# A change to a kernel

A Trainium2 kernel in raw Bass. Each change is traced through the code before it is run; then its result is given, and at the end why.

## The inputs

From the reference program:

~~~python
kernel_name = 'mk_gnn_resnorm_d1_gnn_r8_cd21a1'
_drawn_inputs = setup_inputs
def setup_inputs(seed: int=0):
    np.random.seed(seed)
    _w = jnp.asarray
    def _rec_inputs():
        import jax
        import jax.numpy as jnp
        _gk = jax.random.key(seed)
        x = -0.000202 + 1 * jax.random.normal(jax.random.fold_in(_gk, 1), (6250, 128), jnp.float32)
        _s = jax.random.randint(jax.random.fold_in(_gk, 2), (100000,), 0, 6250, jnp.int32)
        _d = jax.random.randint(jax.random.fold_in(_gk, 3), (100000,), 0, 6250, jnp.int32)
        _loop = jnp.arange(6250, dtype=jnp.int32)
        src = jnp.concatenate([_s, _d, _loop])
        dst = jnp.concatenate([_d, _s, _loop])
        _o = jnp.argsort(dst, stable=True)
        src = src[_o]
        dst = dst[_o]
        edge_attr_128 = 2.93046e-05 + 1.00006 * jax.random.normal(jax.random.fold_in(_gk, 11), (206250, 128), jnp.float32)
        return (x, src, dst, edge_attr_128)
    x, src, dst, edge_attr_128 = _rec_inputs()
    def _L0_gnn_setup():
        import jax, jax.numpy as jnp
        import numpy as np
        N_NODES = 6250
        N_EDGES = 80000
        D_NODE = 128
        D_EDGE = 128
        IN_NF = D_NODE + D_EDGE
        H_NF = 256
        OUT_NF = 128
        key = jax.random.key(seed)
        k1, k2, k3, k4, k5, k6, k7 = jax.random.split(key, 7)
        node_feats = jax.random.normal(k1, (N_NODES, D_NODE), dtype=jnp.float32)
        edge_index = jax.random.randint(k2, (2, N_EDGES), 0, N_NODES, dtype=jnp.int64)
        edge_attr = jax.random.normal(k3, (N_EDGES, D_EDGE), dtype=jnp.float32)
        s1 = 1.0 / np.sqrt(IN_NF)
        s2 = 1.0 / np.sqrt(H_NF)
        W1 = jax.random.uniform(k4, (IN_NF, H_NF), jnp.float32, -s1, s1)
        b1 = jax.random.uniform(k5, (H_NF,), jnp.float32, -s1, s1)
        W2 = jax.random.uniform(k6, (H_NF, OUT_NF), jnp.float32, -s2, s2)
        b2 = jax.random.uniform(k7, (OUT_NF,), jnp.float32, -s2, s2)
        return {'node_feats': node_feats, 'edge_index': edge_index, 'edge_attr': edge_attr, 'W1': W1, 'b1': b1, 'W2': W2, 'b2': b2}
    _L0_gnn_all = _L0_gnn_setup()
    _L0_gnn_in = {k: v for k, v in _L0_gnn_all.items() if k in ('W1', 'b1', 'W2', 'b2')}
    del _L0_gnn_all
    return {'x': x, 'src': src, 'dst': dst, 'edge_attr_128': edge_attr_128, 'L0_gnn_W1': _L0_gnn_in['W1'], 'L0_gnn_b1': _L0_gnn_in['b1'], 'L0_gnn_W2': _L0_gnn_in['W2'], 'L0_gnn_b2': _L0_gnn_in['b2']}
def setup_inputs(seed=0):
    import zlib
    import numpy as np
    out = dict(_drawn_inputs(seed))
    spreads = {}
    factors = {'L0_gnn_b1': 4.203}
    for name, (base, spread) in spreads.items():
        noise = np.random.default_rng([zlib.crc32(name.encode()), seed]).standard_normal(out[name].shape)
        drawn = base * np.exp(spread * noise) if base else spread * noise
        out[name] = jnp.asarray(drawn.astype(out[name].dtype))
    for name, factor in factors.items():
        out[name] = (out[name] * factor).astype(out[name].dtype)
    return out
~~~

## The kernel

This version passes the check below. Parts that the changes do not touch are left out, as marked.

~~~python
import concourse.bass as bass
from concourse import mybir
from contextlib import ExitStack
def kernel_body(nc, x, src, edge_attr, w1, b1, w2, b2, out):
    f32, i32, bf16, f16 = mybir.dt.float32, mybir.dt.int32, mybir.dt.bfloat16, mybir.dt.float16
    u16, u8 = mybir.dt.uint16, mybir.dt.uint8
    ALU = mybir.AluOpType
    ACT = mybir.ActivationFunctionType
    AX = mybir.AxisListType
    P = 128
    NODES, D = x.shape
    EDGES = edge_attr.shape[0]
    HID = w1.shape[1]
    EPS = 1e-5
    DMA = 16
    T = 3
    C = 4
    NB = 42
    W = 149
    S = C * P
    assert NB * W >= NODES and (T * P + NB * (C - 1)) // C < P
    FULL = EDGES // P
    assert FULL % T == 0
    REST = EDGES - P * FULL
    G = FULL // T + 1
    COLS = G * T
    PAD = NB * W
    DW = D + 1
    RW = C * DW
    Y = 324
    BATCH = 36
    PART = 12
    BC = BATCH * T
    RAW = G - Y
    TILES = RAW * T
    PARTS = ((0, 492), (492, TILES))
    PIECES = ((0, 0, 156), (0, 156, 492), (1, 492, TILES))
    PW = max(c1 - c0 for _, c0, c1 in PIECES)
    MAIN = (Y - 1) * T
    BATCHES = -(-Y // BATCH)
    GP = BATCHES * BATCH
    PLACES = [min((s + 1) * BATCH, Y) * S for s in range(BATCHES)] + [Y * S + PARTS[k][1] * P for k in range(2)]
    SEGS = len(PLACES)
    BLOCKS = PLACES[-1] // S + NB
    AFTER = [max(0, -(-(n - NB * (S - 1)) // S)) for n in PLACES[:-1]] + [BLOCKS]
    ENDS = [n // S for n in PLACES[:-1]] + [BLOCKS]
    UNUSED = -(-PLACES[-1] // S)
    LISTS = [(n, min(n + 512, BLOCKS)) for n in range(0, BLOCKS, 512)]
    WINDOWS = [(0, BLOCKS)] + [(AFTER[j - 1], ENDS[j]) for j in range(1, SEGS)]
    WINDOW_AT = [sum(b - a for a, b in WINDOWS[:j]) for j in range(SEGS + 1)]
    BLOCK_FROM = 86
    AHEAD = 4
    EARLY = Y - BLOCK_FROM
    LG = 2
    LSLOTS = 4
    RSLOTS = 4
    SORTS = 3
    BSLOTS = 12
    BLKS = 7
    BANKS = 4
    LR = 2
    RLOADS = 4
    LT = LR * T
    RGROUPS = LR * RLOADS
    LOADS_R = TILES // LT
    LOADS_A = PARTS[0][1] // LT
    assert TILES % LT == 0 and PARTS[0][1] % LT == 0
    RAW_FROM = 16
    PIECE_FROM = (0, 20, 140)
    NT = NODES // P
    NREST = NODES - P * NT
    QT = 4
    CHUNKS = NT // QT + 1
    SLOTS = 6
    assert NT % QT == 0 and D == P and HID == 2 * P
    BIG = 12582912.0
    X_AT = 6
    LIST_AT = 2
    CLEAR_AT = 14
    def groups_of(s):
        return min(BATCH, Y - s * BATCH)
    def parts_of(s):
        return [(c, min(PART, groups_of(s) - c)) for c in range(0, groups_of(s), PART)]
    def tiles_of(c):
        return 1 if c == CHUNKS - 1 else QT
    def tiles_after(g):
        slow, fast = max(0, min(g, BLOCK_FROM) - RAW_FROM + 1), max(0, g - BLOCK_FROM)
        return min((12 * slow + 17 * fast) // 10, TILES)
    def after_group(n):
        return next((g for g in range(Y) if tiles_after(g) > n), Y)
    def free_at(j):
        if j < RLOADS:
            return -1
        n = (j - RLOADS + 1) * LT - 1
        return min(after_group(n) + 5, Y)
# ... lines 96 to 100 left out
    bounce = nc.dram_tensor("bounce", ((BLOCKS + NB) * P, RW), f32, kind="Internal").ap()
    bounce_v = bounce.rearrange("(n p) c -> p n c", p=P)
    bounce_e = bounce.rearrange("r (k c) -> (r k) c", c=DW)
    chunk_start = nc.dram_tensor("chunk_start", (BATCHES, NB, BATCH), f16, kind="Internal").ap()
    ZB = 8
    zero_pieces = [(n, min(ZB, BLOCKS - n)) for n in range(UNUSED, BLOCKS, ZB)]
    with ExitStack() as ctx:
        ctx.enter_context(nc.allow_non_contiguous_dma(reason="b1 as a column, chunk starts"))
        def sb(name, shape, dt):
            return ctx.enter_context(nc.sbuf_tensor(name, shape, dt))
        def pb(name, banks=1):
            return ctx.enter_context(nc.psum_tensor(name, [P, 512 * banks], f32))
        def sem(name):
            return ctx.enter_context(nc.semaphore(name))
        ACC = PAD + W
        RING_W = BSLOTS * COLS // 2
        ARENA = max(RING_W, (NT + 1) * D + ACC)
        arena = sb("arena", [P, ARENA], f32)
        ring = arena[:, 0:RING_W].bitcast(f16).rearrange("p (s c) -> p s c", c=COLS)
# ... lines 120 to 124 left out
        q16 = sb("q16", [P, COLS], f16)
# ... lines 126 to 150 left out
        raw_cnt = sb("raw_cnt", [P, 2, NB], f32)
# ... lines 152 to 154 left out
        TABLES = (NT + 1) * D
# ... lines 156 to 158 left out
        LIST_W = WINDOW_AT[-1] + WINDOW_AT[-1] % 2
# ... lines 160 to 163 left out
        c_neg = sb("c_neg", [NB, Y], f32)
# ... lines 165 to 180 left out
        last_i, last_neg = sb("last_i", [NB, 1], i32), sb("last_neg", [NB, 1], f32)
        spare_f = sb("spare_f", [NB, 1], f32)
        marks = sb("marks", [NB + 1, Y, 2], bf16)
        step = sb("step", [NB + 1, 4, P], bf16)
        block_at = sb("block_at", [1, BLOCKS], i32)
        block_row = sb("block_row", [1, BLOCKS], i32)
        zero_row = sb("zero_row", [1, NB], i32)
# ... lines 188 to 193 left out
        before = sb("before", [P, G], f16)
# ... lines 195 to 197 left out
        row_iota = sb("row_iota", [NB, P], bf16)
# ... lines 199 to 209 left out
        bias = sb("bias", [1, D], f32)
# ... lines 211 to 225 left out
        def p_block(n):
            if n < EARLY:
                return (p_raw, p_y)[n % 2][:, 0:W]
            i = (n - EARLY) % BANKS
            return p_sort[i // 2][:, i % 2 * 512:i % 2 * 512 + W]
# ... lines 231 to 272 left out
        base_ready = sem("base_ready")
        raw_key_ready = sem("raw_key_ready")
        raw_counted = sem("raw_counted")
        raw_cnt_ready = sem("raw_cnt_ready")
        raw_total_done = sem("raw_total_done")
        end_ready = sem("end_ready")
        end_done = sem("end_done")
# ... lines 280 to 290 left out
        product_ready = sem("product_ready")
# ... lines 292 to 295 left out
        marked = sem("marked")
# ... lines 297 to 325 left out
        LOADS = -(-(Y - 1) // LG)
        def load_of(g):
            return g // LG
        def tile_of(g):
            return data_rest[:, :, :] if g == Y - 1 else data[:, g % (LSLOTS * LG), :, :]
        def upper(g, k):
            return p_last[:, g % 2 * DW:(g % 2 + 1) * DW] if k == C - 1 else p_sort[g % 2][:, k * DW:(k + 1) * DW]
        def lower(g, k):
            return p_sort[g % 2][:, 512 + k * D:512 + (k + 1) * D]
        def p_mark(s):
            return p_rank if s else p_y
        def landed_before(g):
            return landed[g % RSLOTS], DMA * (g // RSLOTS)
# ... lines 339 to 351 left out
            def load_data(i):
                n = min(LG, Y - 1 - i * LG)
                at = i % LSLOTS
                if i >= LSLOTS:
                    sp.wait_ge(sorted_, (i - LSLOTS + 1) * LG)
                sp.dma_start(data[:, at * LG:at * LG + n, :, 0:D],
                             edges_v[:, i * LG * T:(i * LG + n) * T, :].rearrange("p (g t) f -> p g t f", t=T)
                             ).then_inc(data_loaded[at], DMA)
            def load_raw(j):
                at = j % RLOADS
                if j >= RLOADS:
                    sp.wait_ge(raw_landed[at], DMA * LT * (j // RLOADS))
                sp.dma_start(raw[:, at * LR:(at + 1) * LR, :, 0:D],
                             edges_v[:, MAIN + j * LT:MAIN + (j + 1) * LT, :].rearrange("p (g t) f -> p g t f", t=T)
                             ).then_inc(raw_loaded[at], DMA)
            def load_starts(s):
                if s >= 2:
                    sp.wait_ge(ranks_done, sum(len(parts_of(r)) for r in range(s - 1)))
                sp.dma_start(starts[:, s % 2, :, :].rearrange("p b g -> p (b g)"),
                             chunk_start[s:s + 1, :, :].rearrange("s b g -> s (b g)").to_broadcast([P, NB * BATCH])
                             ).then_inc(starts_loaded[s % 2], DMA)
# ... lines 373 to 462 left out
            def write_raw(n):
                j = n // LT
                at = j % RLOADS
                if n % LT == 0:
                    pool.wait_ge(raw_loaded[at], DMA * (j // RLOADS + 1))
                    pool.wait_ge(raw_key_ready, j + 1)
                for i, (_, c0, _) in enumerate(PIECES):
                    if n == c0:
                        pool.wait_ge(raw_placed, i + 1)
                pool.indirect_dma_start(
                    out=bounce_e[:, :], out_offset=bass.IndirectOffsetOnAxis(ap=raw_at[:, n:n + 1], axis=0),
                    in_=raw[:, n // T % RGROUPS, n % T, :], in_offset=None).then_inc(raw_landed[at], DMA)
# ... lines 475 to 493 left out
        def _(act):
# ... lines 495 to 499 left out
            nc.scalar.copy(wab[:, :, :], p_y[:, 0:2 * D].rearrange("p (b c) -> p b c", c=D))
            nc.scalar.copy(bias[:, :], p_y[0:1, 2 * D:3 * D]).then_inc(wab_ready, 1)
            def write_keys(i):
                n = min(LG, Y - 1 - i * LG)
                at = i % LSLOTS
                if i >= LSLOTS:
                    act.wait_ge(sorted_, (i - LSLOTS + 1) * LG)
                nc.scalar.copy(data[:, at * LG:at * LG + n, :, D:DW],
                               key_f[:, i * LG * T:(i * LG + n) * T].rearrange("p (g t o) -> p g t o", t=T, o=1)
                               ).then_inc(key_ready, 1)
            def write_raw_keys(j):
                at = j % RLOADS
                if j >= RLOADS:
                    act.wait_ge(raw_landed[at], DMA * LT * (j // RLOADS))
                nc.scalar.copy(raw[:, at * LR:(at + 1) * LR, :, D:DW],
                               key_f[:, Y * T + j * LT:Y * T + (j + 1) * LT].rearrange("p (g t o) -> p g t o", t=T, o=1)
                               ).then_inc(raw_key_ready, 1)
            def take_ranks(s, c, count):
                c0, n = parts_of(s)[c]
                act.wait_ge(ranks_done, count + 1)
                if s:
                    act.wait_ge(product_ready, count + 1 - len(parts_of(s - 1)))
                nc.scalar.copy(
                    ranks[:, :, c0 * T:(c0 + n) * T].rearrange("p b (g t) -> p b g t", t=T),
                    p_rank[:, 0:NB * n].rearrange("p (b g) -> p b g", g=n).unsqueeze(3).to_broadcast(
                        [P, NB, n, T])).then_inc(ranks_ready, 1)
            def make_step(g):
                if g >= 4:
                    act.wait_ge(marked, g - 3)
                nc.scalar.activation(step[0:NB, g % 4, :], row_iota[:, :], ACT.Sign, bias=c_neg[:, g:g + 1]
                                     ).then_inc(step_ready, 1)
            def take_byte1(g):
                if g == Y - 1:
                    act.wait_ge(rest_loaded, DMA)
                else:
                    i = load_of(g)
                    act.wait_ge(data_loaded[i % LSLOTS], DMA * (i // LSLOTS + 1))
                if g >= SORTS:
                    act.wait_ge(sorted_, g - SORTS + 1)
                nc.scalar.activation(byte1[:, g % SORTS, :, :], tile_of(g)[:, :, 0:D].bitcast(u8)[:, :, 1::4], ACT.Copy,
                                     scale=256.0).then_inc(byte1_ready, 1)
            for b in range(NB):
                act.wait_ge(hot_ready, b + 1)
                for k, (c0, c1) in enumerate(PARTS):
                    here = ring[:, b % BSLOTS, Y * T + c0:Y * T + c1]
                    last = nc.scalar.activation(here, here, ACT.Copy, accum_out=raw_cnt[:, k, b:b + 1])
                last.then_inc(raw_counted, 1)
            act.wait_ge(nodes_ready, 1)
            act.wait_ge(rest_filled, 1)
            nc.scalar.copy(data_rest[:, :, D:DW], key_f[:, (Y - 1) * T:Y * T].unsqueeze(2))
            for i in range(LSLOTS - 1):
                write_keys(i)
            for j in range(RLOADS):
                write_raw_keys(j)
            act.wait_ge(c4_ready, 1)
            act.wait_ge(step_filled, 1)
            for g in range(4):
                make_step(g)
            act.wait_ge(rows_cleared, 1)
            take_byte1(0)
            take_byte1(1)
            count = 0
            for c in range(len(parts_of(0))):
                take_ranks(0, c, count)
                count += 1
                for g in range(4 + c * 12, min(16 + c * 12, BATCH)):
                    make_step(g)
            for g in range(Y):
                s, i = divmod(g, BATCH)
                if g % LG == 0 and load_of(g) + LSLOTS - 1 < LOADS:
                    write_keys(load_of(g) + LSLOTS - 1)
                if g + 2 < Y:
                    take_byte1(g + 2)
                act.wait_ge(sorted_, g + 1)
                if g >= RSLOTS:
                    act.wait_ge(*landed_before(g))
                to = rows[:, g % RSLOTS, :]
                nc.scalar.copy(to[:, (C - 1) * DW:RW].bitcast(bf16)[:, 1::2], upper(g, C - 1)).then_inc(last_taken, 1)
# ... lines 578 to 581 left out
                for j in range(RLOADS, LOADS_R):
                    if free_time[j] == g:
                        write_raw_keys(j)
                if s + 1 < BATCHES:
                    for j in (2 * i, 2 * i + 1):
                        if j < groups_of(s + 1):
                            make_step((s + 1) * BATCH + j)
                    if i in (24, 27, 30) and (i - 24) // 3 < len(parts_of(s + 1)):
                        take_ranks(s + 1, (i - 24) // 3, count)
                        count += 1
                n = g - X_AT
                if 0 <= n - 1 < NT + 1:
                    act.wait_ge(y_done, n)
                    nc.scalar.copy(y0[:, n - 1, :], p_y[:, P:2 * P]).then_inc(y0_ready, 1)
                if 0 <= n < NT + 1:
                    act.wait_ge(x_t_done, n + 1)
                    nc.scalar.copy(x_t[:, :], p_y[:, 0:P]).then_inc(x_t_ready, 1)
            for j in range(RLOADS, LOADS_R):
                if free_time[j] == Y:
                    at = j % RLOADS
                    write_raw_keys(j)
                    act.dma_start(raw[:, at * LR:(at + 1) * LR, :, 0:D],
                                  edges_v[:, MAIN + j * LT:MAIN + (j + 1) * LT, :].rearrange(
                                      "p (g t) f -> p g t f", t=T)).then_inc(raw_loaded[at], DMA)
            def root(s, n, count):
                act.wait_ge(moments_ready, count + 1)
                nc.scalar.activation(std[:, s, 0:n], mv[:, s, 0:n, 1], ACT.Sqrt, bias=eps[:, :]
                                     ).then_inc(std_ready, 1)
            def normalise(c, s, n, tile):
                act.wait_ge(scale_ready, c + 1)
                for t in range(n):
                    last = nc.scalar.activation(y0[:, tile + t, :], z_tiles[:, s, t, :], ACT.Identity,
                                                bias=shift[:, s, t:t + 1], scale=rstd[:, s, t:t + 1])
                last.then_inc(result_ready, 1)
            def store_chunk(c):
                act.wait_ge(result_ready, c + 1)
                act.dma_start(out_v[:, c * QT:(c + 1) * QT, :], y0[:, c * QT:(c + 1) * QT, :]
                              ).then_inc(stored, DMA)
# ... lines 620 to 630 left out
        def _(dve):
# ... lines 632 to 636 left out
            nc.vector.memset(adjust[:, :], 0.0)
            nc.vector.memset(step[:, :, :], 1.0).then_inc(step_filled, 1)
            nc.vector.memset(node_f[:, MAIN:Y * T], float(PAD)).then_inc(node_step, 1)
            dve.wait_ge(src_loaded, 3 * DMA)
            nc.vector.tensor_copy(node_f[:, 0:MAIN], src_i[:, 0:MAIN])
# ... lines 642 to 646 left out
            dve.wait_ge(node_step, 3)
            nc.vector.tensor_scalar(quot, quot, BIG, None, ALU.add).then_inc(node_step, 1)
            dve.wait_ge(node_step, 4)
            nc.vector.tensor_scalar(q16[:, :], quot, BIG, None, ALU.subtract).then_inc(node_step, 1)
            dve.wait_ge(node_step, 5)
            for b in range(NB):
                if b >= BSLOTS:
                    dve.wait_ge(hot_counted, b - BSLOTS + 1)
                    dve.wait_ge(raw_counted, b - BSLOTS + 1)
                nc.vector.tensor_scalar(ring[:, b % BSLOTS, :], q16[:, :], float(b), None, ALU.is_equal
                                        ).then_inc(hot_ready, 1)
                if b == BSLOTS - 1:
                    nc.vector.scalar_tensor_tensor(key_f[:, :], q16[:, :], -float(W), node_f, ALU.mult, ALU.add
                                                   ).then_inc(nodes_ready, 1)
                    q_t = q16[:, :].rearrange("p (g t) -> p g t", t=T)
# ... lines 662 to 675 left out
            dve.wait_ge(wab_ready, 1)
            nc.vector.tensor_tensor(wab[:, 0, :], wab[:, 0, :], ident[:, :], ALU.add).then_inc(wab_fixed, 1)
            dve.wait_ge(raw_counted, NB)
            nc.vector.tensor_copy(raw_cnt16[:, :, :], raw_cnt[:, :, :]).then_inc(raw_cnt_ready, 1)
            dve.wait_ge(hot_counted, NB)
            nc.vector.tensor_scalar(cnt, p_sort[0][0:NB, 0:Y], 1.0 / C, (C - 1.0) / C - 0.5 + 0.5 / C,
                                    ALU.mult, ALU.add).then_inc(table_step, 1)
            dve.wait_ge(table_step, 1)
            nc.vector.tensor_scalar(cnt, cnt, BIG, None, ALU.add).then_inc(table_step, 1)
            dve.wait_ge(table_step, 2)
            nc.vector.tensor_scalar(n16[:, :], cnt, BIG, None, ALU.subtract).then_inc(n_ready, 1)
            dve.wait_ge(c_done, 1)
            p_c = p_sort[1][0:NB, 0:Y]
            nc.vector.tensor_scalar(c_neg[:, :], p_c, -1.0, 0.5, ALU.mult, ALU.add)
            nc.vector.tensor_scalar(c4[:, 0:Y], p_c, float(C), None, ALU.mult).then_inc(c4_ready, 1)
            dve.wait_ge(n_ready, 1)
            nc.vector.tensor_tensor(u_f, p_c, n16[:, :], ALU.add).then_inc(table_step, 1)
            dve.wait_ge(table_step, 3)
            dve.wait_ge(node_step, 8)
            nc.vector.tensor_scalar(u_f, u_f, float(P), last_neg[:, :], ALU.subtract, ALU.mult).then_inc(table_step, 1)
            dve.wait_ge(table_step, 4)
            nc.vector.tensor_tensor(n16[:, :], n16[:, :], u_f, ALU.add).then_inc(n_fixed, 1)
# ... lines 698 to 772 left out
            def compare_list():
                nc.vector.tensor_tensor_scan(last_k[:, :], before[0:NB, P:P + SEGS], totals[:, :], 0.0, ALU.mult, ALU.add
                                             ).then_inc(table_step, 1)
                dve.wait_ge(table_step, 23)
                nc.vector.tensor_tensor(last_k[:, :], last_k[:, :], totals[:, :], ALU.subtract).then_inc(table_step, 1)
                dve.wait_ge(table_step, 24)
                nc.vector.tensor_tensor(first_k[:, :], first_k[:, :], last_k[:, :], ALU.add).then_inc(table_step, 1)
                dve.wait_ge(table_step, 25)
                nc.vector.tensor_tensor(last_k[:, :], first_k[:, :], wide[:, :], ALU.add)
                nc.vector.tensor_tensor(shift_c[:, :], upto[:, :], wide[:, :], ALU.subtract).then_inc(table_step, 1)
                dve.wait_ge(table_step, 26)
                nc.vector.tensor_tensor(shift_c[:, :], shift_c[:, :], first_k[:, :], ALU.subtract).then_inc(table_step, 1)
                dve.wait_ge(table_step, 27)
                nc.vector.tensor_scalar(shift16[:, :], shift_c[:, :], begin, None, ALU.add).then_inc(table_step, 1)
            def compare_segment(j):
                p0, p1 = WINDOWS[j]
                here = slice(WINDOW_AT[j], WINDOW_AT[j + 1])
                nc.vector.tensor_scalar(beyond[:, here], block_iota[:, p0:p1], last_k[:, j:j + 1], None, ALU.is_ge
                                        ).then_inc(table_step, 1)
                dve.wait_ge(table_step, 29 + j)
                nc.vector.scalar_tensor_tensor(reached[:, here], block_iota[:, p0:p1], first_k[:, j:j + 1],
                                               beyond[:, here], ALU.is_ge, ALU.subtract).then_inc(reached_ready, 1)
            def take_list(i):
                p0, p1 = LISTS[i // 2]
                dve.wait_ge(reached_done, i + 1)
                if i % 2 == 0:
                    nc.vector.scalar_tensor_tensor(block_row[:, p0:p1], p_raw[0:1, 0:p1 - p0], float(P),
                                                   block_iota_p[0:1, p0:p1], ALU.mult, ALU.add).then_inc(blocks_ready, 1)
                else:
                    nc.vector.tensor_scalar(block_at[:, p0:p1], p_raw[0:1, 0:p1 - p0], float(W), None, ALU.mult
                                            ).then_inc(blocks_ready, 1)
            def make_bucket(s, b):
                n = groups_of(s) * T
                if s and b == 0:
                    dve.wait_ge(ranks_done, sum(len(parts_of(r)) for r in range(s)))
                return nc.vector.tensor_scalar(buckets[:, b, 0:n], q16[:, s * BC:s * BC + n], float(b), None,
                                               ALU.is_equal)
            def place_rows(s):
                n = groups_of(s)
                dve.wait_ge(marked, s * BATCH + n)
                halves = p_mark(s)[:, 0:2 * n].rearrange("p (g h) -> p g h", h=2)
                nc.vector.tensor_scalar(both[:, 0:n], halves[:, :, 0], row_2[:, :], None, ALU.add).then_inc(both_ready, 1)
                dve.wait_ge(both_ready, 2 * s + 1)
                nc.vector.tensor_tensor(both[:, 0:n], both[:, 0:n], halves[:, :, 1], ALU.add).then_inc(both_ready, 1)
                dve.wait_ge(both_ready, 2 * s + 2)
                nc.vector.tensor_scalar(row_at[:, s * BATCH:s * BATCH + n], both[:, 0:n], 0.5, None, ALU.mult
                                        ).then_inc(rows_placed, 1)
            def multiply(s, c, count):
                c0, n = parts_of(s)[c]
                dve.wait_ge(ranks_ready, count + 1)
                here = slice(c0 * T, (c0 + n) * T)
                nc.vector.tensor_tensor(product[:, :, here], buckets[:, :, here], ranks[:, :, here], ALU.mult
                                        ).then_inc(product_ready, 1)
            def halve(s, c, count):
                c0, n = parts_of(s)[c]
                dve.wait_ge(product_ready, count + 1)
                nc.vector.tensor_tensor(halved[:, :, 0:n * T], product[:, 0:NB // 2, c0 * T:(c0 + n) * T],
                                        product[:, NB // 2:NB, c0 * T:(c0 + n) * T], ALU.add).then_inc(halved_ready, 1)
            def add_up(s, c, count):
                c0, n = parts_of(s)[c]
                at = s * BC + c0 * T
                dve.wait_ge(halved_ready, count + 1)
                nc.vector.tensor_reduce(slot_f[:, at:at + n * T], halved[:, :, 0:n * T].rearrange("p b c -> p c b"),
                                        AX.X, ALU.add).then_inc(summed, 1)
            def finish_slots(s, c, count):
                c0, n = parts_of(s)[c]
                at = s * BC + c0 * T
                dve.wait_ge(summed, count + 1)
                nc.vector.tensor_tensor(slot_f[:, at:at + n * T], slot_f[:, at:at + n * T], adjust[:, at:at + n * T],
                                        ALU.add).then_inc(slots_ready, 1)
            def rank_raw(i, j):
                k, c0, c1 = PIECES[i]
                n = c1 - c0
                if 0 <= j - 2:
                    b = j - 2
                    dve.wait_ge(raw_scanned, i * NB + b + 1)
                    if i == 0:
                        nc.vector.tensor_copy(raw_end[:, b:b + 1], raw_scan[:, b % 2, n - 1:n])
                    nc.vector.copy_predicated(raw_place[:, c0:c1], raw_hot[:, b % 3, 0:n].bitcast(u16),
                                              raw_scan[:, b % 2, 0:n]).then_inc(raw_copied, 1)
                if 0 <= j - 1 < NB:
                    b = j - 1
                    dve.wait_ge(raw_hot_ready, i * NB + b + 1)
                    begin_at = raw_end[:, b:b + 1] if i == 1 else raw_base[:, k, b:b + 1]
                    nc.vector.tensor_tensor_scan(raw_scan[:, b % 2, 0:n], before[:, P:P + n], raw_hot[:, b % 3, 0:n],
                                                 begin_at, ALU.mult, ALU.add).then_inc(raw_scanned, 1)
                if j < NB:
                    nc.vector.tensor_scalar(raw_hot[:, j % 3, 0:n], q16[:, Y * T + c0:Y * T + c1], float(j), None,
                                            ALU.is_equal).then_inc(raw_hot_ready, 1)
                if j == NB + 1:
                    dve.wait_ge(raw_copied, (i + 1) * NB)
                    nc.vector.tensor_copy(raw_at[:, c0:c1], raw_place[:, c0:c1]).then_inc(raw_placed, 1)
# ... lines 865 to 871 left out
            def begin_group(g):
                if g == Y - 1:
                    dve.wait_ge(rest_loaded, DMA)
                else:
                    i = load_of(g)
                    dve.wait_ge(data_loaded[i % LSLOTS], DMA * (i // LSLOTS + 1))
                if g >= SORTS:
                    dve.wait_ge(sorted_, g - SORTS + 1)
            def take_byte0(g):
                nc.vector.tensor_copy(byte0[:, g % SORTS, :, :], tile_of(g)[:, :, 0:D].bitcast(u8)[:, :, 0::4]
                                      ).then_inc(byte0_ready, 1)
            def make_place(g):
                if g % PART == 0:
                    dve.wait_ge(slots_ready, g // PART + 1)
                for t in range(T):
                    nc.vector.tensor_scalar(place[:, g % SORTS, t, :], slot_iota[:, :, :].rearrange("p k r -> p (k r)"),
                                            slot_f[:, g * T + t:g * T + t + 1], None, ALU.is_equal)
            def make_onehot(n):
                dve.wait_ge(block_loaded[n % BLKS], DMA * (n // BLKS + 1))
                if n >= 2:
                    dve.wait_ge(block_done, n - 1)
                keys = blk[:, n % BLKS, :].rearrange("p (k c) -> p k c", c=DW)[:, :, D:DW]
                nc.vector.tensor_tensor(onehot[:, n % 2, :, :], node_iota[:, :].unsqueeze(1).to_broadcast([P, C, W]),
                                        keys.to_broadcast([P, C, W]), ALU.is_equal).then_inc(onehot_ready, 1)
            def add_block(n):
                at = dve.value_load(block_at[0:1, n:n + 1], min_val=0, max_val=PAD)
                dve.wait_ge(block_done, n + 1)
                if n:
                    dve.wait_ge(block_added, n)
                here = acc[:, bass.ds(at, W)]
                nc.vector.tensor_tensor(here, here, p_block(n), ALU.add).then_inc(block_added, 1)
            def sum_block(n):
                make_onehot(n)
                if n >= 2:
                    add_block(n - 2)
            count = 1
            for g in range(Y):
                s, i = divmod(g, BATCH)
                begin_group(g)
                make_place(g)
                take_byte0(g)
                if g == 0:
                    place_rows(0)
                if g == LIST_AT:
                    compare_list()
                if g == LIST_AT + 1:
                    for j in range(SEGS):
                        compare_segment(j)
                if 0 <= g - LIST_AT - 3 < 2 * len(LISTS):
                    take_list(g - LIST_AT - 3)
                if g in (1, 2):
                    multiply(0, g, count)
                    halve(0, g, count)
                    add_up(0, g, count)
                    finish_slots(0, g, count)
                    count += 1
                if s + 1 < BATCHES:
                    b0, many = (3 * (i - 3), 3) if s == 0 else (2 * i, 2)
                    if 0 <= b0 < NB:
                        for b in range(b0, b0 + many):
                            last = make_bucket(s + 1, b)
                        if b == NB - 1:
                            last.then_inc(bucket_ready, 1)
                    if i == 20:
                        place_rows(s + 1)
                    c, kind = divmod(i - 25, 3)
                    if 0 <= c < len(parts_of(s + 1)):
                        if kind == 0:
                            multiply(s + 1, c, count)
                        elif kind == 1:
                            halve(s + 1, c, count)
                            add_up(s + 1, c, count)
                        else:
                            finish_slots(s + 1, c, count)
                            count += 1
                for j in range(3 * g, 3 * g + 3):
                    if j < NB + 2:
                        rank_raw(0, j)
                for piece in (1, 2):
# ... lines 951 to 975 left out
            def scales(c, s, n):
                dve.wait_ge(std_ready, c + 1)
                nc.vector.reciprocal(rstd[:, s, 0:n], std[:, s, 0:n]).then_inc(rstd_ready, 1)
                dve.wait_ge(rstd_ready, c + 1)
                nc.vector.scalar_tensor_tensor(shift[:, s, 0:n], mv[:, s, 0:n, 0], -1.0, rstd[:, s, 0:n],
                                               ALU.mult, ALU.mult).then_inc(scale_ready, 1)
# ... lines 982 to 988 left out
        def _(pe):
# ... lines 990 to 1053 left out
            def mark(g):
                pe.wait_ge(step_ready, g + 1)
                s = g // BATCH
                if g % BATCH == 0 and g:
                    pe.wait_ge(ranks_ready, sum(len(parts_of(r)) for r in range(s)))
                nc.tensor.matmul(p_mark(s)[:, g % BATCH * 2:(g % BATCH + 1) * 2], lhsT=step[:, g % 4, :],
                                 rhs=marks[:, g, :], start=True, stop=True).then_inc(marked, 1)
            def rank(s, c, count):
                c0, n = parts_of(s)[c]
                if c == 0:
                    pe.wait_ge(bucket_ready, s + 1)
                    pe.wait_ge(starts_loaded[s % 2], DMA * (s // 2 + 1))
                if c == 0 and s:
                    pe.wait_ge(both_ready, 2 * s + 2)
                if count >= 1:
                    pe.wait_ge(ranks_ready, count)
                to = p_rank[:, 0:NB * n].rearrange("p (b g) -> p b g", g=n)
                hot = buckets[:, :, c0 * T:(c0 + n) * T].rearrange("p b (g t) -> p b g t", t=T)
                for t in range(T):
                    nc.tensor.matmul(to, lhsT=before[:, 0:P], rhs=hot[:, :, :, t], start=(t == 0), stop=False)
                nc.tensor.matmul(to, lhsT=ident16[:, :], rhs=starts[:, s % 2, :, c0:c0 + n], start=False, stop=True
                                 ).then_inc(ranks_done, 1)
            pe.wait_ge(marks_ready, 1)
            count = 0
            rank(0, 0, 0)
            count += 1
            for g in range(12):
                mark(g)
            for c in range(1, len(parts_of(0))):
                rank(0, c, count)
                count += 1
                for g in range(c * 12, c * 12 + 12):
                    mark(g)
            def make_list(i):
                p0, p1 = LISTS[i // 2]
                pe.wait_ge(reached_ready, SEGS)
                pe.wait_ge(base_ready, 1)
                if i:
                    pe.wait_ge(blocks_ready, i)
                inside = [(j, max(p0, a), min(p1, b)) for j, (a, b) in enumerate(WINDOWS) if max(p0, a) < min(p1, b)]
                for j, a, b in inside:
                    at = WINDOW_AT[j] - WINDOWS[j][0]
                    last = nc.tensor.matmul(p_raw[0:1, a - p0:b - p0], lhsT=name16[:, :] if i % 2 else shift16[:, j:j + 1],
                                            rhs=reached[:, at + a:at + b], start=(j == 0), stop=(j == inside[-1][0]))
                last.then_inc(reached_done, 1)
            def sum_block(n):
                pe.wait_ge(block_loaded[n % BLKS], DMA * (n // BLKS + 1))
                free = n - 2 if n < EARLY else n - BANKS if n >= EARLY + BANKS else -1
                if free >= 0:
                    pe.wait_ge(block_added, free + 1)
                pe.wait_ge(onehot_ready, n + 1)
                for k in range(C):
                    last = nc.tensor.matmul(p_block(n), lhsT=blk[:, n % BLKS, k * DW:k * DW + D],
                                            rhs=onehot[:, n % 2, k, :], start=(k == 0), stop=(k == C - 1))
                last.then_inc(block_done, 1)
            def sort(g):
                if g == Y - 1:
                    pe.wait_ge(nodes_ready, 1)
                else:
                    pe.wait_ge(key_ready, load_of(g) + 1)
                if g >= 2:
                    pe.wait_ge(rows_ready, g - 1)
                pe.wait_ge(byte1_ready, g + 1)
                pe.wait_ge(byte0_ready, g + 1)
                tile = tile_of(g)
                for k in range(C):
                    if k == C - 1 and g:
                        pe.wait_ge(last_taken, g)
                    for t in range(T):
                        lhsT = place[:, g % SORTS, t, k * P:(k + 1) * P]
                        nc.tensor.matmul(upper(g, k), lhsT=lhsT, rhs=tile[:, t, :].bitcast(bf16)[:, 1::2],
                                         start=(t == 0), stop=(t == T - 1))
                        nc.tensor.matmul(lower(g, k), lhsT=lhsT, rhs=byte1[:, g % SORTS, t, :],
                                         start=(t == 0), stop=False)
                        last = nc.tensor.matmul(lower(g, k), lhsT=lhsT, rhs=byte0[:, g % SORTS, t, :],
                                                start=False, stop=(t == T - 1))
                last.then_inc(sorted_, 1)
            for g in range(Y):
                s, i = divmod(g, BATCH)
                sort(g)
                if 0 <= g - LIST_AT - 2 < 2 * len(LISTS):
                    make_list(g - LIST_AT - 2)
                if s + 1 < BATCHES:
                    for j in (2 * i - 2, 2 * i - 1):
                        if 0 <= j < groups_of(s + 1):
                            mark((s + 1) * BATCH + j)
                    if i in (21, 24, 27) and (i - 21) // 3 < len(parts_of(s + 1)):
                        rank(s + 1, (i - 21) // 3, count)
                        count += 1
                n = g - X_AT
                if 0 <= n < NT + 1:
# ... lines 1145 to 1148 left out
                    if n:
                        pe.wait_ge(x_t_ready, n)
                    nc.tensor.transpose(p_y[:, 0:P], y0[:, n, :], ident[:, :]).then_inc(x_t_done, 1)
                if 0 <= n - 1 < NT + 1:
                    m = n - 1
# ... lines 1154 to 1159 left out
                if g == BLOCK_FROM:
                    pe.wait_ge(y0_ready, NT + 1)
                    pe.wait_ge(blocks_ready, 2 * len(LISTS))
                if g >= BLOCK_FROM:
                    sum_block(g - BLOCK_FROM)
# ... lines 1165 to 1177 left out
_INS = ['x', 'src', 'edge_attr_128', 'L0_gnn_W1', 'L0_gnn_b1', 'L0_gnn_W2', 'L0_gnn_b2']
def kernel(**inputs):
# ... lines 1180 to 1185 left out
    for name in _INS:
        a = _np.ascontiguousarray(inputs[name])
        arrays[f"in_{name}_dram"] = a
        args.append(nc.dram_tensor(f"in_{name}_dram", a.shape, _mybir.dt.from_np(a.dtype), kind="ExternalInput").ap())
    args.append(nc.dram_tensor("out_0_dram", inputs["x"].shape, _mybir.dt.float32, kind="ExternalOutput").ap())
# ... lines 1191 to 1194 left out
~~~

## The check

Each version is built for the chip and then run in the instruction-level simulator with its race detector on. The run must end, and the outputs must be finite and agree with the reference within bounds. A version can fail by a data race, a semaphore race, a deadlock, NaN or inf, wrong values, a read of memory that it has not written, or a refusal by the build. The simulator fills memory that was never written with NaN and refuses most reads of bytes that still belong to an earlier tile.

## Change 1, to the kernel above

~~~diff
--- before.py
+++ after.py
@@ -34,9 +34,10 @@
     RAW = G - Y
     TILES = RAW * T
     PARTS = ((0, 492), (492, TILES))
-    PIECES = ((0, 0, 156), (0, 156, 492), (1, 492, TILES))
+    PIECES = ((0, 0, 132), (0, 132, 492), (1, 492, TILES))
     PW = max(c1 - c0 for _, c0, c1 in PIECES)
     MAIN = (Y - 1) * T
+    BEGIN_B = Y * T + PARTS[1][0]
     BATCHES = -(-Y // BATCH)
     GP = BATCHES * BATCH
     PLACES = [min((s + 1) * BATCH, Y) * S for s in range(BATCHES)] + [Y * S + PARTS[k][1] * P for k in range(2)]
@@ -65,8 +66,8 @@
     LOADS_R = TILES // LT
     LOADS_A = PARTS[0][1] // LT
     assert TILES % LT == 0 and PARTS[0][1] % LT == 0
-    RAW_FROM = 16
-    PIECE_FROM = (0, 20, 140)
+    RAW_FROM = 24
+    PIECE_FROM = (0, 24, 140)
     NT = NODES // P
     NREST = NODES - P * NT
     QT = 4
@@ -74,11 +75,17 @@
     SLOTS = 6
     assert NT % QT == 0 and D == P and HID == 2 * P
     BIG = 12582912.0
-    X_AT = 6
-    LIST_AT = 2
-    CLEAR_AT = 14
+    X_AT = 10
+    LIST_AT = 44
+    CLEAR_AT = 62
+    STEPS = 12
+    def steps_with(s, i):
+        per, at = (2, 0) if s else (4, 7)
+        return [(s + 1) * BATCH + j for j in range(per * (i - at), per * (i - at) + per) if i >= at and j < groups_of(s + 1)]
+    def first_steps(g):
+        return range(9 * g, 9 * g + 9) if 0 <= g < 4 else ()
     def groups_of(s):
-        return min(BATCH, Y - s * BATCH)
+        return max(0, min(BATCH, Y - s * BATCH))
     def parts_of(s):
         return [(c, min(PART, groups_of(s) - c)) for c in range(0, groups_of(s), PART)]
     def tiles_of(c):
@@ -181,7 +188,7 @@
         last_i, last_neg = sb("last_i", [NB, 1], i32), sb("last_neg", [NB, 1], f32)
         spare_f = sb("spare_f", [NB, 1], f32)
         marks = sb("marks", [NB + 1, Y, 2], bf16)
-        step = sb("step", [NB + 1, 4, P], bf16)
+        step = sb("step", [NB + 1, STEPS, P], bf16)
         block_at = sb("block_at", [1, BLOCKS], i32)
         block_row = sb("block_row", [1, BLOCKS], i32)
         zero_row = sb("zero_row", [1, NB], i32)
@@ -273,6 +280,7 @@
         base_ready = sem("base_ready")
         raw_key_ready = sem("raw_key_ready")
         raw_counted = sem("raw_counted")
+        part_b_counted = sem("part_b_counted")
         raw_cnt_ready = sem("raw_cnt_ready")
         raw_total_done = sem("raw_total_done")
         end_ready = sem("end_ready")
@@ -524,9 +532,9 @@
                     p_rank[:, 0:NB * n].rearrange("p (b g) -> p b g", g=n).unsqueeze(3).to_broadcast(
                         [P, NB, n, T])).then_inc(ranks_ready, 1)
             def make_step(g):
-                if g >= 4:
-                    act.wait_ge(marked, g - 3)
-                nc.scalar.activation(step[0:NB, g % 4, :], row_iota[:, :], ACT.Sign, bias=c_neg[:, g:g + 1]
+                if g >= STEPS:
+                    act.wait_ge(marked, g - STEPS + 1)
+                nc.scalar.activation(step[0:NB, g % STEPS, :], row_iota[:, :], ACT.Sign, bias=c_neg[:, g:g + 1]
                                      ).then_inc(step_ready, 1)
             def take_byte1(g):
                 if g == Y - 1:
@@ -540,10 +548,8 @@
                                      scale=256.0).then_inc(byte1_ready, 1)
             for b in range(NB):
                 act.wait_ge(hot_ready, b + 1)
-                for k, (c0, c1) in enumerate(PARTS):
-                    here = ring[:, b % BSLOTS, Y * T + c0:Y * T + c1]
-                    last = nc.scalar.activation(here, here, ACT.Copy, accum_out=raw_cnt[:, k, b:b + 1])
-                last.then_inc(raw_counted, 1)
+                here = ring[:, b % BSLOTS, Y * T:BEGIN_B]
+                nc.scalar.activation(here, here, ACT.Copy, accum_out=raw_cnt[:, 0, b:b + 1]).then_inc(raw_counted, 1)
             act.wait_ge(nodes_ready, 1)
             act.wait_ge(rest_filled, 1)
             nc.scalar.copy(data_rest[:, :, D:DW], key_f[:, (Y - 1) * T:Y * T].unsqueeze(2))
@@ -553,17 +559,11 @@
                 write_raw_keys(j)
             act.wait_ge(c4_ready, 1)
             act.wait_ge(step_filled, 1)
-            for g in range(4):
-                make_step(g)
             act.wait_ge(rows_cleared, 1)
             take_byte1(0)
+            take_ranks(0, 0, 0)
             take_byte1(1)
-            count = 0
-            for c in range(len(parts_of(0))):
-                take_ranks(0, c, count)
-                count += 1
-                for g in range(4 + c * 12, min(16 + c * 12, BATCH)):
-                    make_step(g)
+            count = 1
             for g in range(Y):
                 s, i = divmod(g, BATCH)
                 if g % LG == 0 and load_of(g) + LSLOTS - 1 < LOADS:
@@ -582,12 +582,16 @@
                 for j in range(RLOADS, LOADS_R):
                     if free_time[j] == g:
                         write_raw_keys(j)
+                for j in first_steps(g):
+                    make_step(j)
+                if g in (3, 7):
+                    take_ranks(0, count, count)
+                    count += 1
                 if s + 1 < BATCHES:
-                    for j in (2 * i, 2 * i + 1):
-                        if j < groups_of(s + 1):
-                            make_step((s + 1) * BATCH + j)
-                    if i in (24, 27, 30) and (i - 24) // 3 < len(parts_of(s + 1)):
-                        take_ranks(s + 1, (i - 24) // 3, count)
+                    for j in steps_with(s, i):
+                        make_step(j)
+                    if i in (22, 26, 30) and (i - 22) // 4 < len(parts_of(s + 1)):
+                        take_ranks(s + 1, (i - 22) // 4, count)
                         count += 1
                 n = g - X_AT
                 if 0 <= n - 1 < NT + 1:
@@ -653,8 +657,10 @@
                 if b >= BSLOTS:
                     dve.wait_ge(hot_counted, b - BSLOTS + 1)
                     dve.wait_ge(raw_counted, b - BSLOTS + 1)
-                nc.vector.tensor_scalar(ring[:, b % BSLOTS, :], q16[:, :], float(b), None, ALU.is_equal
+                nc.vector.tensor_scalar(ring[:, b % BSLOTS, 0:BEGIN_B], q16[:, 0:BEGIN_B], float(b), None, ALU.is_equal
                                         ).then_inc(hot_ready, 1)
+                nc.vector.tensor_scalar(ring[:, b % BSLOTS, BEGIN_B:COLS], q16[:, BEGIN_B:COLS], float(b), None,
+                                        ALU.is_equal, ALU.add, accum_out=raw_cnt[:, 1, b:b + 1]).then_inc(part_b_counted, 1)
                 if b == BSLOTS - 1:
                     nc.vector.scalar_tensor_tensor(key_f[:, :], q16[:, :], -float(W), node_f, ALU.mult, ALU.add
                                                    ).then_inc(nodes_ready, 1)
@@ -676,6 +682,7 @@
             dve.wait_ge(wab_ready, 1)
             nc.vector.tensor_tensor(wab[:, 0, :], wab[:, 0, :], ident[:, :], ALU.add).then_inc(wab_fixed, 1)
             dve.wait_ge(raw_counted, NB)
+            dve.wait_ge(part_b_counted, NB)
             nc.vector.tensor_copy(raw_cnt16[:, :, :], raw_cnt[:, :, :]).then_inc(raw_cnt_ready, 1)
             dve.wait_ge(hot_counted, NB)
             nc.vector.tensor_scalar(cnt, p_sort[0][0:NB, 0:Y], 1.0 / C, (C - 1.0) / C - 0.5 + 0.5 / C,
@@ -910,41 +917,42 @@
                 begin_group(g)
                 make_place(g)
                 take_byte0(g)
-                if g == 0:
+                if g == 6:
                     place_rows(0)
                 if g == LIST_AT:
                     compare_list()
-                if g == LIST_AT + 1:
-                    for j in range(SEGS):
-                        compare_segment(j)
-                if 0 <= g - LIST_AT - 3 < 2 * len(LISTS):
-                    take_list(g - LIST_AT - 3)
-                if g in (1, 2):
-                    multiply(0, g, count)
-                    halve(0, g, count)
-                    add_up(0, g, count)
-                    finish_slots(0, g, count)
+                if 0 <= g - LIST_AT - 1 < SEGS:
+                    compare_segment(g - LIST_AT - 1)
+                if 0 <= g - LIST_AT - SEGS - 1 < 2 * len(LISTS):
+                    take_list(g - LIST_AT - SEGS - 1)
+                if g in (7, 11):
+                    multiply(0, count, count)
+                elif g in (8, 12):
+                    halve(0, count, count)
+                    add_up(0, count, count)
+                elif g in (9, 13):
+                    finish_slots(0, count, count)
                     count += 1
                 if s + 1 < BATCHES:
-                    b0, many = (3 * (i - 3), 3) if s == 0 else (2 * i, 2)
+                    b0, many = (4 * (i - 9), 4) if s == 0 else (2 * i, 2)
                     if 0 <= b0 < NB:
-                        for b in range(b0, b0 + many):
+                        for b in range(b0, min(b0 + many, NB)):
                             last = make_bucket(s + 1, b)
                         if b == NB - 1:
                             last.then_inc(bucket_ready, 1)
                     if i == 20:
                         place_rows(s + 1)
-                    c, kind = divmod(i - 25, 3)
+                    c, kind = divmod(i - 25, 4)
                     if 0 <= c < len(parts_of(s + 1)):
                         if kind == 0:
                             multiply(s + 1, c, count)
                         elif kind == 1:
                             halve(s + 1, c, count)
                             add_up(s + 1, c, count)
-                        else:
+                        elif kind == 2:
                             finish_slots(s + 1, c, count)
                             count += 1
-                for j in range(3 * g, 3 * g + 3):
+                for j in range(2 * g, 2 * g + 2):
                     if j < NB + 2:
                         rank_raw(0, j)
                 for piece in (1, 2):
@@ -1056,7 +1064,7 @@
                 s = g // BATCH
                 if g % BATCH == 0 and g:
                     pe.wait_ge(ranks_ready, sum(len(parts_of(r)) for r in range(s)))
-                nc.tensor.matmul(p_mark(s)[:, g % BATCH * 2:(g % BATCH + 1) * 2], lhsT=step[:, g % 4, :],
+                nc.tensor.matmul(p_mark(s)[:, g % BATCH * 2:(g % BATCH + 1) * 2], lhsT=step[:, g % STEPS, :],
                                  rhs=marks[:, g, :], start=True, stop=True).then_inc(marked, 1)
             def rank(s, c, count):
                 c0, n = parts_of(s)[c]
@@ -1074,16 +1082,8 @@
                 nc.tensor.matmul(to, lhsT=ident16[:, :], rhs=starts[:, s % 2, :, c0:c0 + n], start=False, stop=True
                                  ).then_inc(ranks_done, 1)
             pe.wait_ge(marks_ready, 1)
-            count = 0
             rank(0, 0, 0)
-            count += 1
-            for g in range(12):
-                mark(g)
-            for c in range(1, len(parts_of(0))):
-                rank(0, c, count)
-                count += 1
-                for g in range(c * 12, c * 12 + 12):
-                    mark(g)
+            count = 1
             def make_list(i):
                 p0, p1 = LISTS[i // 2]
                 pe.wait_ge(reached_ready, SEGS)
@@ -1131,14 +1131,19 @@
             for g in range(Y):
                 s, i = divmod(g, BATCH)
                 sort(g)
-                if 0 <= g - LIST_AT - 2 < 2 * len(LISTS):
-                    make_list(g - LIST_AT - 2)
+                if 0 <= g - LIST_AT - SEGS < 2 * len(LISTS):
+                    make_list(g - LIST_AT - SEGS)
+                for j in first_steps(g - 1):
+                    mark(j)
+                if g in (2, 6):
+                    rank(0, count, count)
+                    count += 1
                 if s + 1 < BATCHES:
-                    for j in (2 * i - 2, 2 * i - 1):
-                        if 0 <= j < groups_of(s + 1):
-                            mark((s + 1) * BATCH + j)
-                    if i in (21, 24, 27) and (i - 21) // 3 < len(parts_of(s + 1)):
-                        rank(s + 1, (i - 21) // 3, count)
+                    if i:
+                        for j in steps_with(s, i - 1):
+                            mark(j)
+                    if i in (21, 25, 29) and (i - 21) // 4 < len(parts_of(s + 1)):
+                        rank(s + 1, (i - 21) // 4, count)
                         count += 1
                 n = g - X_AT
                 if 0 <= n < NT + 1:
~~~

### Trace

1. The diff, in order.
- `PIECES` splits at 132, not 156; `BEGIN_B` is new; `RAW_FROM` is 24, `PIECE_FROM` (0, 24, 140).
- `X_AT` is 10, `LIST_AT` 44, `CLEAR_AT` 62, `STEPS` 12; `steps_with` and `first_steps` are new; `groups_of` is clamped at 0.
- `step` has 12 slots; semaphore `part_b_counted` is new.
- Scalar queue: `make_step` ring, `raw_cnt` for part 0 only, steps and `take_ranks` moved into the group loop.
- Vector queue: ring compare split, with `accum_out` into `raw_cnt[:, 1, b]`; `place_rows(0)` at g=6; list work spread out; `multiply`, `halve`, `finish_slots` for batch 0 at 7/11, 8/12, 9/13; buckets from i=9, four per group; raw ranking two per group.
- Tensor queue: marks, ranks and lists of batch 0 moved into the loop.

2. Constants. EDGES=206250 gives FULL=1611, G=538, COLS=1614, RAW=214, TILES=642. BATCHES=9, SEGS=11, BLOCKS=484+42=526, so there are two lists and four list halves. `BEGIN_B`=972+492=1464.

3. Split count. Part 1 covers ring columns 1464 to 1613, 150 wide as in `PARTS[1]`. The scalar queue now reads only 972 to 1463, which `hot_ready` covers, since that increment sits on the compare of columns 0:1464. `raw_cnt[:, 1, b]` is written by the Vector accumulator in fp32 and `part_b_counted >= NB` stands before the copy to `raw_cnt16`. Ring slot reuse at b=12 waits `hot_counted` 1 and `raw_counted` 1. The second compare overwrites only columns that the Vector queue itself wrote, on the same queue. Closed.

4. Step ring. Scalar g=0 makes steps 0..8, g=1 makes 9..17. Step 12 waits `marked >= 1`, step 17 waits 6. Tensor g=1 runs `first_steps(0)` and marks 0..8 after sort(1); the scalar queue reaches its g=1 steps after `sorted_ >= 2`. Next, steps 18..26 wait at most 15, with 18 marks issued by Tensor g=2; steps 27..35 wait at most 24 of 27. Batch 1: scalar i=7..15 makes four each, marks follow at i=8..16. Later batches: i=0..17, marks 1..18. No circular wait here.

5. `p_y` and `p_rank`. Could the transpose at g=10 overwrite the marks of batch 0? `place_rows(0)` at Vector g=6 finishes its reads before its own wait `both_ready` 2, and sort(10) waits `byte0_ready` 11, issued later on that queue. Closed. Mark 36 into `p_rank` at g=8 waits `ranks_ready` 3, which the scalar queue supplies at g=7 after rank(0,2) at Tensor g=6.

6. Does `place_rows(0)` at g=6 come too late for the four row slots? The scalar queue at g=4 waits `landed[0] >= 16`, which needs row positions from the Vector queue. Sort(5) then waits `last_taken` 5. Vector g=6 needs only `sorted_ >= 4`, and sort(4) can run with `last_taken` 4 and `rows_ready` 3. All 36 marks are issued by Tensor g=4. Whether the rest of the row copies wait for slot 0 sooner lies in the lines left out. No cycle is shown by the printed lines.

7. Lists. `compare_list` at 44, segments at 45..55; segment j waits `table_step` 29+j, its own increment. Tensor g=55 runs `make_list(0)`, waiting `reached_ready` 11, met by Vector g=55. `take_list(0)` is at 56, `make_list(1)` at 56 waits `blocks_ready` 1; the last take is at 59. The Tensor wait for four `blocks_ready` stands at g=86. Transposes run from g=10 to 58 with products to 59, also before 86. Closed.

8. Pieces. Widths are 132, 360, 150; `before[:, P:P + n]` reaches 488 of 538. Piece 0 needs j up to 43, done at g=21, before `RAW_FROM` 24. The schedule of piece 1 is in left-out lines; `write_raw` still waits `raw_placed`.

9. Slots of batch 0. `count` starts at 1 on the Vector queue. At g=7 `multiply(0, 1, 1)`, g=8 halve and add, g=9 finish, count 2. At g=11 `multiply(0, 2, 2)`, g=12, g=13. `make_place(12)` needs `slots_ready` 2 from g=9, `make_place(24)` needs 3 from g=13. The waits are met in time.

10. Are the operands still batch 0's at g=11? `multiply` reads `buckets[:, :, here]` with here = 72:108, all 42 buckets. `make_bucket(1, b)` writes `buckets[:, b, 0:n]` with n=108 from `q16[:, 108:216]`; there is no batch index in the buffer. Its start is `b0 = 4 * (i - 9)`: g=9 writes b=0..3 and g=10 writes b=4..7. Its only guard is `ranks_done >= 3`, which rank(0,2) meets from Tensor g=6 and which covers the Tensor reads, not the later multiply. Before the change the multiplies were at g=1 and 2 and the buckets began at g=3.

11. So at g=11 buckets 0..7, columns 72:108, hold the one-hots of groups 60..71, multiplied by the ranks of groups 24..35. Edges of those groups in buckets 0..7 lose their rank, unless the later edge at the same place has the same bucket; others gain a foreign rank. `slot_f` for 12*384=4608 edges is then wrong for roughly a third. `make_place` compares it with `slot_iota`: an edge is dropped or lands on another's slot, where data and key are summed. All of it is finite.

12. Is it a race instead? Both instructions are on the Vector queue, which is strict FIFO, but the Trainium skill's VectorE page warns that a same-engine read-after-write still needs a semaphore. At g=9, `rank_raw(0, 18)` is issued after the buckets with increments, and `rank_raw(0, 19)` waits `raw_scanned` 18 from it; g=10 has the same with 20 and 21. So the bucket writes have completed before the multiply, and the stale content is deterministic. At g=11 the multiply is followed by `make_bucket(1, 8..11)`, a write after a read on the same in-order queue; that the detector reports it is possible but less likely.

13. Later batches: `multiply(s+1, c)` at i=25, 29, 33, finish at 27, 31, 35; buckets for the next batch start at the next i=0. Rank at 21, 25, 29, take at 22, 26, 30. Those hold.

14. Weighing: the overwrite in steps 10 and 11 happens on every schedule and spoils over a thousand of 206250 edges, each a term of order one in sums of about 33. Scalar and Tensor waits resolve, so the run should end. Forecast: finite but wrong outputs; a same-queue race report or a hidden cycle at the row slots are the lesser risks.

Verdict before the run: it gives wrong values (chance of passing: 4 in 100).

### Result

The version failed with a data race.

~~~text
RaceCondition: Single-core race (core 0)
WRITE(arena) without proper synchronization with prior op WRITE(arena) which is DVE instruction #16, but this WRITE is only synchronized with DVE instructions through #15.
Prior Instruction I-16877 : DVE TensorScalarPtr out=[dt.float16@arena_set+1464:[[25358, 128], [1, 150]], dt.float32@raw_cnt_set+42:[[84, 128], [1, 1]]] in=[dt.float16@q16_set+1464:[[1614, 128], [1, 150]], 0] op0=AluOpType.is_equal reverse0=False op1=AluOpType.add reverse1=False apply_transpose=False is_tensor_scalar_addr=False is_scalar_tensor_tensor=False is_tensor_tensor_scan=False negate_second_output=False  update:S[part_b_counted]++1
Current Instruction I-16907 : DVE TensorScalarPtr out=[dt.float16@arena_set+1464:[[25358, 128], [1, 150]], dt.float32@raw_cnt_set+54:[[84, 128], [1, 1]]] in=[dt.float16@q16_set+1464:[[1614, 128], [1, 150]], 12] op0=AluOpType.is_equal reverse0=False op1=AluOpType.add reverse1=False apply_transpose=False is_tensor_scalar_addr=False is_scalar_tensor_tensor=False is_tensor_tensor_scan=False negate_second_output=False  update:S[part_b_counted]++1
~~~

## Trying a fix

`raw_cnt_set+42` and `+54` are `raw_cnt[:, 1, 0]` and `raw_cnt[:, 1, 12]`: the second compare of b=0 and that of b=12, both writing columns 1464 to 1613 of ring slot 0. The change split the compare. `hot_counted` and `raw_counted` prove only `hot_ready`, now on the first compare, #15; #16 follows it, and nothing waits for its `part_b_counted`. Step 3 wrongly took queue order as enough. The reuse waits must imply both halves. With the second compare issued first, `hot_ready` comes after both; a wait on `part_b_counted` would cure the loop. Steps 10 and 11 show the same slip, reuse too early: `buckets` from i=9, before `multiply(0, 2, 2)`. They move to i=12, five per group.

~~~diff
--- before.py
+++ after.py
@@ -658,8 +658,8 @@
                     dve.wait_ge(hot_counted, b - BSLOTS + 1)
                     dve.wait_ge(raw_counted, b - BSLOTS + 1)
+                nc.vector.tensor_scalar(ring[:, b % BSLOTS, BEGIN_B:COLS], q16[:, BEGIN_B:COLS], float(b), None,
+                                        ALU.is_equal, ALU.add, accum_out=raw_cnt[:, 1, b:b + 1]).then_inc(part_b_counted, 1)
                 nc.vector.tensor_scalar(ring[:, b % BSLOTS, 0:BEGIN_B], q16[:, 0:BEGIN_B], float(b), None, ALU.is_equal
                                         ).then_inc(hot_ready, 1)
-                nc.vector.tensor_scalar(ring[:, b % BSLOTS, BEGIN_B:COLS], q16[:, BEGIN_B:COLS], float(b), None,
-                                        ALU.is_equal, ALU.add, accum_out=raw_cnt[:, 1, b:b + 1]).then_inc(part_b_counted, 1)
                 if b == BSLOTS - 1:
                     nc.vector.scalar_tensor_tensor(key_f[:, :], q16[:, :], -float(W), node_f, ALU.mult, ALU.add
@@ -935,5 +935,5 @@
                     count += 1
                 if s + 1 < BATCHES:
-                    b0, many = (4 * (i - 9), 4) if s == 0 else (2 * i, 2)
+                    b0, many = (5 * (i - 12), 5) if s == 0 else (2 * i, 2)
                     if 0 <= b0 < NB:
                         for b in range(b0, min(b0 + many, NB)):
~~~

At b=12 the existing waits now reach past both compares of b=0, and the last `hot_ready` covers every ring write. `halve(0, 2, 2)` at g=12 waits `product_ready` 3 before bucket 0 is overwritten; nine groups end with bucket 41 at g=20, before `rank(1, 0)` at Tensor g=21. No space is added. What remains is the left-out row copies against `place_rows(0)` at g=6, a possible deadlock, and left-out schedules; a pass is somewhat likelier than not. Chance of passing: 64 in 100.

The patched version passed the check.

The pass confirms that the swap closes the reported race; the patched version was not run on a chip. It cures the fault; the Scalar count of each `b` now starts only after the tail compare of that `b`. The bucket hunk was not tested alone; with the buckets left at i=9, a wait for `product_ready` 3 in `make_bucket` would deadlock, since the multiply that raises it comes later on the same queue. The Tensor increments of `hot_counted` and some of the waits of later `arena` reuse lie in left-out lines, so these were inferred.

"nothing waits" is false: `dve.wait_ge(part_b_counted, NB)` follows the loop. "every ring write" omits Scalar's `nc.scalar.activation(here, here, ...)`.

## Why change 1 failed

The rule, from the message, is that two Vector writes of the same bytes also need proper synchronization: a semaphore path or an explicit drain. In the passing kernel one compare wrote all columns before `hot_ready`, so the chain to `raw_counted` at slot reuse carried that path for the tail columns as well.

On a chip this pair should be harmless (not run). The Trainium skill's VectorE page, for its measured stale reads, names one intervening DVE op as enough. Here more than twenty Vector instructions lie between, and the Scalar queue no longer reads the tail columns. The page measures reads after writes, not this pair.

The trace in hindsight. Step 3 closed on "The second compare overwrites only columns that the Vector queue itself wrote, on the same queue". Following `raw_counted` 1 back to `hot_ready` 1 would have shown that the path stops at the head compare.

Step 12 applied the same-engine warning to a read after a write only. It also called a report on `make_bucket(1, 8..11)` after `multiply(0, 2, 2)` less likely. No printed Vector wait on `product_ready` 3 stands between them at g=11, but the message concerns two writes, so it does not settle whether this write after a read would be reported (not run).

The bucket overwrite of steps 10 and 11 is real by the code, but the run stopped earlier. The patched version lacks it: the last multiply stays at g=11 and the buckets start at g=12, after the wait in `halve`.

Step 14 weighed only faults in the group loop and named none in the earlier ring loop. Step 1 misreports some moves, though nothing turns on it: `rank(0, 0, 0)` and `take_ranks(0, 0, 0)` stay before the group loop, and `make_list` was in it already.

To carry over. When a compute instruction that rewrites a ring slot in SBUF is split in two, trace for each half a semaphore path from its own completion, or from that of a later compute instruction on its queue, to the reuse of the slot, or find an explicit drain between, even when both writes are on the same engine. A wait that covered the whole instruction may now cover only the half that kept the increment, unless both halves are compute instructions on one queue and that half is issued last.
